# Pool work order in the pipelined feed-forward stage, and the instruction used to separate loop waits from certain Vector and Pool operations in all three stages

A Trainium2 kernel in raw Bass, reviewed for correctness before it was run.

## The reference

~~~python
import numpy as np
import jax
import jax.numpy as jnp
def _softmax(x, axis=-1):
    return jax.nn.softmax(x, axis=axis)
def _gelu(x):
    return jax.nn.gelu(x, approximate=True)
def _silu(x):
    return jax.nn.silu(x)
def _sigmoid(x):
    return jax.nn.sigmoid(x)
def _layernorm(x, axis=-1, eps=1e-05):
    m = jnp.mean(x, axis=axis, keepdims=True)
    v = jnp.var(x, axis=axis, keepdims=True)
    return (x - m) / jnp.sqrt(v + eps)
def _scatter_add(tgt, idx, src, axis=0):
    return tgt.at[idx].add(src)
def _segment_sum(src, seg, n):
    return jax.ops.segment_sum(src, seg, n)
kernel_name = 'mk_xattn_ffn_d1_seqx_r4_3b887f'
def setup_inputs(seed: int=0):
    np.random.seed(seed)
    _w = jnp.asarray
    def _rec_inputs():
        import jax
        import jax.numpy as jnp
        _rk = jax.random.key(seed)
        x = 7.22e-05 + 1 * jax.random.normal(jax.random.fold_in(_rk, 1), (8, 512, 256), jnp.float32)
        _lenS = 512 - jax.random.randint(jax.random.fold_in(_rk, 7), (8,), 0, max(1, 512 // 4) + 1, jnp.int32)
        _lenS2 = 1024 - jax.random.randint(jax.random.fold_in(_rk, 8), (8,), 0, max(1, 1024 // 4) + 1, jnp.int32)
        _ctx_1024P = jax.random.normal(jax.random.fold_in(_rk, 11), (8, 16, 256), jnp.float32)
        _ctx_1024c = jax.random.dirichlet(jax.random.fold_in(_rk, 511), 0.3 * jnp.ones((16,), jnp.float32), (8, 1024))
        _ctx_1024t = jnp.einsum('bsk,bkd->bsd', _ctx_1024c, _ctx_1024P)
        _ctx_1024t = _ctx_1024t * jax.lax.rsqrt(jnp.mean(jnp.square(_ctx_1024t)) + 1e-12) * 0.953939
        ctx_1024 = -1.39393e-06 + 0.999914 * (_ctx_1024t + 0.3 * jax.random.normal(jax.random.fold_in(_rk, 611), (8, 1024, 256), jnp.float32))
        _validS = jnp.arange(512)[None, :] < _lenS[:, None]
        _validS2 = jnp.arange(1024)[None, :] < _lenS2[:, None]
        _causal = jnp.tril(jnp.ones((512, 512), dtype=bool))
        mask_BxS2_bf1 = jnp.ones((8, 1024), dtype=bool)
        return (x, ctx_1024, mask_BxS2_bf1)
    x, ctx_1024, mask_BxS2_bf1 = _rec_inputs()
    def _L0_xattn_setup():
        import jax, jax.numpy as jnp
        import numpy as np
        HEADS = 16
        DIM_HEAD = 64
        SCALE = DIM_HEAD ** (-0.5)
        key = jax.random.key(seed)
        ks = jax.random.split(key, 6)
        B, Nq, Nkv, D = (4, 512, 256, 256)
        inner = HEADS * DIM_HEAD
        return {'x': jax.random.normal(ks[0], (B, Nq, D), dtype=jnp.float32), 'context': jax.random.normal(ks[1], (B, Nkv, D), dtype=jnp.float32), 'mask': jnp.ones((B, Nkv), dtype=bool), 'Wq': jax.random.normal(ks[2], (inner, D), dtype=jnp.float32) * D ** (-0.5), 'Wkv': jax.random.normal(ks[3], (2 * inner, D), dtype=jnp.float32) * D ** (-0.5), 'Wout': jax.random.normal(ks[4], (D, inner), dtype=jnp.float32) * inner ** (-0.5), 'b_out': jnp.zeros((D,), dtype=jnp.float32)}
    _L0_xattn_all = _L0_xattn_setup()
    _L0_xattn_in = {k: v for k, v in _L0_xattn_all.items() if k in ('Wq', 'Wkv', 'Wout', 'b_out')}
    del _L0_xattn_all
    def _L0_ffn_setup():
        import jax, jax.numpy as jnp
        import numpy as np
        LN_EPS = 1e-05
        def layer_norm(x, g, b):
            mu = jnp.mean(x, axis=-1, keepdims=True)
            var = jnp.mean(jnp.square(x - mu), axis=-1, keepdims=True)
            return (x - mu) * jax.lax.rsqrt(var + LN_EPS) * g + b
        def ternary_quant(w):
            scale = 1.0 / jnp.clip(jnp.mean(jnp.abs(w)), 1e-05)
            wq = jnp.clip(jnp.round(w * scale), -1.0, 1.0) / scale
            return w + jax.lax.stop_gradient(wq - w)
        key = jax.random.key(seed)
        ks = jax.random.split(key, 3)
        dim, hidden = (256, 1024)
        B, S = (8, 256)
        x = jax.random.normal(ks[0], (B, S, dim), dtype=jnp.float32)
        w1 = jax.random.normal(ks[1], (hidden, dim), dtype=jnp.float32) * 0.02
        w2 = jax.random.normal(ks[2], (dim, hidden), dtype=jnp.float32) * 0.02
        return {'x': x, 'ln1_g': jnp.ones((dim,), jnp.float32), 'ln1_b': jnp.zeros((dim,), jnp.float32), 'w1': w1, 'b1': jnp.zeros((hidden,), jnp.float32), 'ln2_g': jnp.ones((hidden,), jnp.float32), 'ln2_b': jnp.zeros((hidden,), jnp.float32), 'w2': w2, 'b2': jnp.zeros((dim,), jnp.float32)}
    _L0_ffn_all = _L0_ffn_setup()
    _L0_ffn_in = {k: v for k, v in _L0_ffn_all.items() if k in ('ln1_g', 'ln1_b', 'w1', 'b1', 'ln2_g', 'ln2_b', 'w2', 'b2')}
    del _L0_ffn_all
    return {'x': x, 'ctx_1024': ctx_1024, 'mask_BxS2_bf1': mask_BxS2_bf1, 'L0_xattn_Wq': _L0_xattn_in['Wq'], 'L0_xattn_Wkv': _L0_xattn_in['Wkv'], 'L0_xattn_Wout': _L0_xattn_in['Wout'], 'L0_xattn_b_out': _L0_xattn_in['b_out'], 'L0_ffn_ln1_g': _L0_ffn_in['ln1_g'], 'L0_ffn_ln1_b': _L0_ffn_in['ln1_b'], 'L0_ffn_w1': _L0_ffn_in['w1'], 'L0_ffn_b1': _L0_ffn_in['b1'], 'L0_ffn_ln2_g': _L0_ffn_in['ln2_g'], 'L0_ffn_ln2_b': _L0_ffn_in['ln2_b'], 'L0_ffn_w2': _L0_ffn_in['w2'], 'L0_ffn_b2': _L0_ffn_in['b2']}
def reference(x, ctx_1024, mask_BxS2_bf1, L0_xattn_Wq, L0_xattn_Wkv, L0_xattn_Wout, L0_xattn_b_out, L0_ffn_ln1_g, L0_ffn_ln1_b, L0_ffn_w1, L0_ffn_b1, L0_ffn_ln2_g, L0_ffn_ln2_b, L0_ffn_w2, L0_ffn_b2):
    import jax
    import jax.numpy as jnp
    def _L0_xattn_ref(x, context, mask, Wq, Wkv, Wout, b_out):
        import jax, jax.numpy as jnp
        import numpy as np
        HEADS = 16
        DIM_HEAD = 64
        SCALE = DIM_HEAD ** (-0.5)
        B, Nq, _ = x.shape
        Nkv = context.shape[1]
        q = x @ Wq.T
        kv = context @ Wkv.T
        k, v = jnp.split(kv, 2, axis=-1)
        q = q.reshape(B, Nq, HEADS, DIM_HEAD).transpose(0, 2, 1, 3)
        k = k.reshape(B, Nkv, HEADS, DIM_HEAD).transpose(0, 2, 1, 3)
        v = v.reshape(B, Nkv, HEADS, DIM_HEAD).transpose(0, 2, 1, 3)
        sim = jnp.einsum('bhid,bhjd->bhij', q, k) * SCALE
        max_neg = -jnp.finfo(sim.dtype).max
        sim = jnp.where(mask[:, None, None, :], sim, max_neg)
        attn = jax.nn.softmax(sim, axis=-1)
        out = jnp.einsum('bhij,bhjd->bhid', attn, v)
        out = out.transpose(0, 2, 1, 3).reshape(B, Nq, HEADS * DIM_HEAD)
        return out @ Wout.T + b_out
    def _L0_ffn_ref(x, ln1_g, ln1_b, w1, b1, ln2_g, ln2_b, w2, b2):
        import jax, jax.numpy as jnp
        import numpy as np
        LN_EPS = 1e-05
        def layer_norm(x, g, b):
            mu = jnp.mean(x, axis=-1, keepdims=True)
            var = jnp.mean(jnp.square(x - mu), axis=-1, keepdims=True)
            return (x - mu) * jax.lax.rsqrt(var + LN_EPS) * g + b
        def ternary_quant(w):
            scale = 1.0 / jnp.clip(jnp.mean(jnp.abs(w)), 1e-05)
            wq = jnp.clip(jnp.round(w * scale), -1.0, 1.0) / scale
            return w + jax.lax.stop_gradient(wq - w)
        h = layer_norm(x, ln1_g, ln1_b)
        h = jnp.einsum('bsd,hd->bsh', h, ternary_quant(w1)) + b1
        h = jax.nn.gelu(h, approximate=False)
        h = layer_norm(h, ln2_g, ln2_b)
        out = jnp.einsum('bsh,dh->bsd', h, ternary_quant(w2)) + b2
        return out
    x = x + _L0_xattn_ref(_layernorm(x, axis=-1), ctx_1024, mask_BxS2_bf1, L0_xattn_Wq, L0_xattn_Wkv, L0_xattn_Wout, L0_xattn_b_out)
    x = x + _L0_ffn_ref(_layernorm(x, axis=-1), L0_ffn_ln1_g, L0_ffn_ln1_b, L0_ffn_w1, L0_ffn_b1, L0_ffn_ln2_g, L0_ffn_ln2_b, L0_ffn_w2, L0_ffn_b2)
    return x
_drawn_inputs = setup_inputs
def setup_inputs(seed=0):
    import zlib
    import numpy as np
    out = dict(_drawn_inputs(seed))
    spreads = {'L0_xattn_b_out': (0.0, 0.1),
     'L0_ffn_ln1_g': (1.0, 0.2),
     'L0_ffn_ln1_b': (0.0, 0.1),
     'L0_ffn_b1': (0.0, 0.1),
     'L0_ffn_ln2_g': (1.0, 0.2),
     'L0_ffn_ln2_b': (0.0, 0.1),
     'L0_ffn_b2': (0.0, 0.1)}
    factors = {}
    for name, (base, spread) in spreads.items():
        noise = np.random.default_rng([zlib.crc32(name.encode()), seed]).standard_normal(out[name].shape)
        drawn = base * np.exp(spread * noise) if base else spread * noise
        out[name] = jnp.asarray(drawn.astype(out[name].dtype))
    for name, factor in factors.items():
        out[name] = (out[name] * factor).astype(out[name].dtype)
    return out
~~~

## The kernel before

This version deadlocked:

~~~text
DeadlockException: Deadlock detected!
simulate(): machine quiescent with 70 timeline(s) still parked — deadlock:
  core 0 I-3915: parked on SemWait { wait: SyncWait { sync_type: semaphore, id: 196, ant_name: Some("out_ready"), wait_mode: sem_ge_imm, wait_value: Some(4), wait_reg: None }, receive_overhead_ns: 0 }
  core 0 I-3999: parked on SemWait { wait: SyncWait { sync_type: semaphore, id: 173, ant_name: Some("fvared"), wait_mode: sem_ge_imm, wait_value: Some(4), wait_reg: None }, receive_overhead_ns: 35 }
  core 0 I-4001: parked on DeviceAcquire { device: Engine { engine: Pool, component: WAIT_STAGE }, role: OTHER, parts: DeviceParts { mask: 65535, mode: 0 } }
  core 0 I-4002: parked on DeviceAcquire { device: Engine { engine: Pool, component: WAIT_STAGE }, role: OTHER, parts: DeviceParts { mask: 65535, mode: 0 } }
  core 0 I-4003: parked on DeviceAcquire { device: Engine { engine: Pool, component: WAIT_STAGE }, role: OTHER, parts: DeviceParts { mask: 65535, mode: 0 } }
  core 0 I-4004: parked on DeviceAcquire { device: Engine { engine: Pool, component: WAIT_STAGE }, role: OTHER, parts: DeviceParts { mask: 65535, mode: 0 } }
  core 0 I-4006: parked on DeviceAcquire { device: Engine { engine: Pool, component: WAIT_STAGE }, role: OTHER, parts: DeviceParts { mask: 65535, mode: 0 } }
  core 0 I-4008: parked on DeviceAcquire { device: Engine { engine: Pool, component: WAIT_STAGE }, role: OTHER, parts: DeviceParts { mask: 65535, mode: 0 } }
[cut]
~~~

Parts that the change does not touch are left out, as marked.

~~~python
from contextlib import ExitStack
import concourse.bass as bass
from concourse import mybir
ALU = mybir.AluOpType
ACT = mybir.ActivationFunctionType
AXES = mybir.AxisListType
F32 = mybir.dt.float32
F32R = mybir.dt.float32r
BF16 = mybir.dt.bfloat16
U8 = mybir.dt.uint8
P = 128
B, NQ, NKV, D = 8, 512, 1024, 256
HEADS, DH = 16, 64
QT = NQ // P
DC = D // P
QUAD = 4
QUADS = HEADS // QUAD
STEPS = B * QUADS
SLOTS = QUAD * QT
KC = NKV // P
NH = NKV // 512
HID = 1024
HC = HID // P
EPS = 1e-5
MASKED = 3e38
LARGEST = 3.4e38
T_LAG, PV_LAG, U_LAG = 6, 7, 8
UNITS = {0: ("v", 0, 2), 1: ("v", 0, 3), 2: ("k", 0, 2), 3: ("k", 0, 3), 4: ("q", 0, 2), 5: ("q", 0, 3),
         8: ("o", -1, 0), 9: ("o", -1, 1), 10: ("k", 1, 0), 11: ("k", 1, 1), 12: ("q", 1, 0), 13: ("q", 1, 1),
         14: ("v", 1, 0), 15: ("v", 1, 1)}
PER_QUAD = {"k": 4, "q": 4, "v": 4, "o": 2}
JOBS = {0: [("wo", -1, 0)], 1: [("wo", -1, 1)], 3: [("vs", 0, 0)], 4: [("vs", 0, 1)], 5: [("wk", 1, 0)],
        6: [("ctx", 1, 0)], 7: [("ctx", 1, 1), ("wq", 1, 0)], 8: [("ctx", 1, 2)], 9: [("ctx", 1, 3)],
        10: [("xn", 1, 0)], 11: [("xn", 1, 1)], 12: [("wv", 1, 0)], 13: [("vs", 0, 2)], 14: [("vs", 0, 3)]}
PIECES = {"wo": 2, "wk": 1, "ctx": 4, "wq": 1, "xn": 2, "wv": 1, "vs": 4}
LOADS = [j for s in range(SLOTS) for j in JOBS.get(s, []) if j[0] != "vs"]
RAW = 4
def valid(i, dn):
    return not isinstance(i, int) or 0 <= i + dn < STEPS
def wait(eng, sem, i, per, off):
    if isinstance(i, int) and per * i + off <= 0:
        return
    eng.wait_ge(sem, per * i + off)
def stand_alone(eng, begun):
    eng.wait_ge(begun, 1)
def at_lag(s, lag):
    x = (s - lag) % SLOTS
    return (s - lag) // SLOTS, x // QT, x % QT
def run_loop(eng, body, first, last):
    for i in range(first, 1):
        body(i)
    with eng.Fori(1, STEPS - 1) as i:
        body(i)
    for i in range(STEPS - 1, last + 1):
        body(i)
def normalize_stage(nc, x, b_out, xnT, y):
    with ExitStack() as ctx:
        sb = lambda name, shape, dt=F32: ctx.enter_context(nc.sbuf_tensor(name, shape, dt))
        sem = lambda name: ctx.enter_context(nc.semaphore(name))
# ... lines 60 to 64 left out
        ident = sb("n_ident", [P, P])
        half = sb("n_half", [P, QT])
        stats = sb("n_stats", [P, 2, QT, 6])
        mv = sb("n_mv", [P, 2, QT, 2])
        var = sb("n_var", [P, 2, QT])
        rstd = sb("n_rstd", [P, 2, QT])
        ps = ctx.enter_context(nc.psum_tensor("n_ps", [P, 2, DC, NQ], F32))
        loaded = [sem(f"n_loaded{u}") for u in range(2)]
        bias_in, const, ident0 = sem("n_bias_in"), sem("n_const"), sem("n_ident0")
        stat, aggr, vared, rstded = sem("n_stat"), sem("n_aggr"), sem("n_vared"), sem("n_rstd_s")
        normed, added, turned, copied = sem("n_normed"), sem("n_added"), sem("n_turned"), sem("n_copied")
        stored = [sem(f"n_stored{u}") for u in range(2)]
        steps = B // 2
        with nc.Block() as block:
            @block.sync
            def _(sp):
                sp.dma_start(bout[:], b_out.unsqueeze(0).partition_broadcast(P)).then_inc(bias_in, 16)
                with sp.Fori(0, steps) as i:
                    for u in range(2):
                        sp.wait_ge(normed, 2 * i + u)
                        sp.wait_ge(added, 2 * i + u)
                        src = x[bass.ds(2 * i + u, 1)].rearrange("o (t p) d -> p (o t) d", p=P)
                        sp.dma_start(rows[:, u], src).then_inc(loaded[u], 16)
                for u in range(2):
                    sp.wait_ge(stored[u], 32 * steps)
            @block.gpsimd
            def _(pool):
                pool.memset(half[:], -0.5).then_inc(const, 1)
                pool.memset(ident[:], 0.0).then_inc(ident0, 1)
                pool.wait_ge(ident0, 1)
# ... lines 95 to 98 left out
                with pool.Fori(0, steps) as i:
                    for u in range(2):
                        pool.wait_ge(vared, 2 * i + u + 1)
                        pool.tensor_tensor(rstd[:, u], var[:, u], half[:], ALU.pow).then_inc(rstded, 1)
                        pool.wait_ge(stored[u], 32 * i)
                        for t in range(QT):
                            last = pool.tensor_tensor(yrow[:, u, t], rows[:, u, t], bout[:], ALU.add)
                        last.then_inc(added, 1)
            @block.vector
            def _(dve):
                with dve.Fori(0, steps) as i:
                    for u in range(2):
                        dve.wait_ge(loaded[u], 16 * i + 16)
                        for t in range(QT):
                            last = dve.bn_stats(stats[:, u, t], rows[:, u, t])
                        last.then_inc(stat, 1)
                        dve.wait_ge(stat, 2 * i + u + 1)
                        stand_alone(dve, loaded[0])
                        for t in range(QT):
                            last = dve.bn_aggr(mv[:, u, t], stats[:, u, t])
                        last.then_inc(aggr, 1)
                        dve.wait_ge(aggr, 2 * i + u + 1)
                        dve.tensor_scalar(var[:, u], mv[:, u, :, 1], EPS, None, ALU.add).then_inc(vared, 1)
                        dve.wait_ge(rstded, 2 * i + u + 1)
                        dve.wait_ge(turned, 2 * i + u)
                        for t in range(QT):
                            last = dve.tensor_scalar(xn[:, u, t], rows[:, u, t], mv[:, u, t, 0:1],
                                                     rstd[:, u, t:t + 1], ALU.subtract, ALU.mult)
                        last.then_inc(normed, 1)
            @block.tensor
# ... lines 129 to 152 left out
def attention_stage(nc, ctxT, mask, wq, wk, wv, wo, xnT, y):
    with ExitStack() as ctx:
        sb = lambda name, shape, dt=F32: ctx.enter_context(nc.sbuf_tensor(name, shape, dt))
        sem = lambda name: ctx.enter_context(nc.semaphore(name))
# ... lines 157 to 176 left out
        s_ps = ctx.enter_context(nc.psum_tensor("s_ps", [P, 2, NH, 512], F32))
        t_ps = ctx.enter_context(nc.psum_tensor("t_ps", [P, 2, NQ], F32))
        pv_ps = ctx.enter_context(nc.psum_tensor("pv_ps", [P, NQ], F32))
        m_ps = ctx.enter_context(nc.psum_tensor("m_ps", [P, 512], F32))
        ident0, ident_ready = sem("ident0"), sem("ident_ready")
        loaded = {j: sem(f"loaded_{j[0]}{j[2]}") for j in LOADS}
        split = {k: sem(f"split_{k}") for k in PIECES}
        unit = {k: sem(f"unit_{k}") for k in PER_QUAD}
        unit_hi = {k: sem(f"unit_hi_{k}") for k in "kq"}
        done = {k: sem(f"done_{k}") for k in PER_QUAD}
        k_lo_a = sem("k_lo_a")
        scored, masked, exped = sem("scored"), sem("masked"), sem("exped")
        inverted, normed = sem("inverted"), sem("normed")
        turned, t_hi, t_lo = sem("turned"), sem("t_hi"), sem("t_lo")
        pv = sem("pv")
        u_hi_ready, u_ready = sem("u_hi_ready"), sem("u_ready")
        mask_loaded, bias_ready = sem("mask_loaded"), sem("bias_ready")
        y_loaded, y_stored = sem("y_loaded"), sem("y_stored")
        def unit_before(i, s):
            while True:
                s -= 1
                if isinstance(i, int) and i + s // SLOTS < -1:
                    return None
                if s % SLOTS in UNITS:
                    kind, dn, m = UNITS[s % SLOTS]
                    if valid(i, dn + s // SLOTS):
                        return kind, dn + s // SLOTS, m
        def unit_to_evacuate(s):
            if (s - 1) % SLOTS not in UNITS:
                return None
            kind, dn, m = UNITS[(s - 1) % SLOTS]
# ... lines 208 to 210 left out
        def _(sp):
# ... lines 212 to 215 left out
            def free_buffer(i, p):
                r, before = 0, p - RAW
                while True:
                    if before < 0:
                        r, before = r - 1, max(x for x in range(len(LOADS)) if x % RAW == p % RAW)
                    kind, dn, m = LOADS[before]
                    if isinstance(i, int) and i + r < -1:
                        return
                    if valid(i, dn + r):
# ... lines 225 to 227 left out
            def load(i, p):
# ... lines 229 to 232 left out
                n, dst = i + dn, raw[:, p % RAW]
                arrived = loaded[LOADS[p]]
                if kind == "wo":
                    src = wo[quad(n)].rearrange("o d h n -> d (o h n)")[:, m * 512:(m + 1) * 512]
# ... lines 237 to 262 left out
        def _(pool):
            pool.memset(ident[:], 0.0).then_inc(ident0, 1)
            pool.wait_ge(ident0, 1)
            pool.affine_select(out=ident[:], in_=ident[:], compare_op=ALU.not_equal, fill=1.0, base=0,
                               pattern=[[-1, P]], channel_multiplier=1).then_inc(ident_ready, 1)
            def operands(job):
                kind, _, m = job
# ... lines 270 to 285 left out
            def before_split(i, kind, dn, m):
                if kind == "vs":
# ... lines 288 to 290 left out
                    return
                wait(pool, loaded[kind, dn, m], i, 32 if kind == "wo" else 16, (32 if kind == "wo" else 16) * (dn + 1))
                if kind == "wo" and m == 0:
                    wait(pool, unit["o"], i, 2, 2 * dn)
                if kind == "wk" or (kind == "ctx" and m == 0):
                    wait(pool, unit["k"], i, 4, 4 * dn)
                if kind == "wq" or (kind == "xn" and m == 0):
                    wait(pool, unit["q"], i, 4, 4 * dn)
                if kind == "wv":
                    wait(pool, unit["v"], i, 4, 4 * dn)
            def body(i):
                for s in range(SLOTS):
                    jobs = [j for j in JOBS.get(s, []) if valid(i, j[1])]
                    for kind, dn, m in jobs:
                        before_split(i, kind, dn, m)
                        src, hi, lo = operands((kind, dn, m))
                        stand_alone(pool, ident_ready)
                        pool.tensor_scalar(hi, src, 1.0, 1.0, ALU.mult, ALU.mult).then_inc(split[kind], 1)
                    for kind, dn, m in jobs:
                        src, hi, lo = operands((kind, dn, m))
                        wait(pool, split[kind], i, 2 * PIECES[kind], 2 * (PIECES[kind] * dn + m) + 1)
                        pool.tensor_tensor(lo, src, hi.bitcast(F32), ALU.subtract).then_inc(split[kind], 1)
                    if s == 12 and valid(i, 1):
                        wait(pool, mask_loaded, i, 16, 32)
                        wait(pool, masked, i, SLOTS, 8)
                        stand_alone(pool, ident_ready)
                        pool.tensor_scalar(mask_bias[:, 0], mask_raw[:], -MASKED, MASKED, ALU.mult,
                                           ALU.add).then_inc(bias_ready, 1)
                    if s == 2 and valid(i, 0):
                        wait(pool, masked, i, SLOTS, 0)
                        stand_alone(pool, ident_ready)
                        pool.tensor_scalar(mask_bias[:, 1], mask_raw[:], -MASKED, MASKED, ALU.mult,
                                           ALU.add).then_inc(bias_ready, 1)
                    dn, g, j = at_lag(s, 1)
                    if valid(i, dn):
                        t = QT * g + j
                        wait(pool, inverted, i, SLOTS, SLOTS * dn + t + 1)
                        tile = probs[:, t % (2 * QT)]
                        stand_alone(pool, ident_ready)
                        pool.tensor_scalar(tile, tile, rinv[:, t:t + 1], 1.0, ALU.mult, ALU.mult).then_inc(normed, 1)
            run_loop(pool, body, -1, STEPS)
        @block.tensor
        def _(pe):
            def three(out, hi, lo, hi2, lo2, start, stop):
                pe.matmul(out, hi, hi2, start=start, stop=False)
                pe.matmul(out, hi, lo2, start=False, stop=False)
                return pe.matmul(out, lo, hi2, start=False, stop=stop)
            def project(kind, m):
                if kind == "k":
                    pair, h = m // 2, m % 2
                    cols = slice(pair * P, (pair + 1) * P)
# ... lines 342 to 364 left out
            def transpose_chunk(i, dn, g, j, r):
                c = KC * g + 2 * j + r
                wait(pe, t_lo, i, 32, 32 * dn + c - 1)
                if j == 0 and r == 0:
                    wait(pe, normed, i, SLOTS, SLOTS * dn + QT * (g + 1))
                for t in range(QT):
# ... lines 371 to 387 left out
            def values(i, dn, g, j, turns):
                for r in range(2):
                    c = KC * g + 2 * j + r
                    if not turns:
                        wait(pe, t_lo, i, 32, 32 * dn + c + 1)
                    if j == 0 and r == 0:
                        wait(pe, u_ready, i, 4, 4 * dn + g)
                        wait(pe, split["vs"], i, 8, 2 * (4 * dn + g + 1))
# ... lines 396 to 398 left out
            def ready(i, kind, dn, m):
                if kind == "k":
                    if m == 0:
                        wait(pe, split["wk"], i, 2, 2 * dn + 2)
                    if m < 2:
                        wait(pe, split["ctx"], i, 8, 8 * dn + 4 * (m + 1))
                elif kind == "q" and m == 0:
                    wait(pe, split["wq"], i, 2, 2 * dn + 2)
                    wait(pe, split["xn"], i, 4, 4 * dn + 4)
                elif kind == "v" and m == 0:
                    wait(pe, split["wv"], i, 2, 2 * dn + 2)
                elif kind == "o" and m == 0:
                    wait(pe, split["wo"], i, 4, 4 * dn + 4)
                    wait(pe, u_ready, i, 4, 4 * dn + 4)
            def body(i):
                for s in range(SLOTS):
# ... lines 415 to 425 left out
                    if s in UNITS and valid(i, UNITS[s][1]):
# ... lines 427 to 432 left out
                        project(kind, m).then_inc(unit[kind], 1)
            pe.wait_ge(ident_ready, 1)
            run_loop(pe, body, -1, STEPS)
        @block.scalar
        def _(act):
# ... lines 438 to 459 left out
            def body(i):
                for s in range(SLOTS):
                    du, gu, ju = at_lag(s, U_LAG)
                    if ju == QT - 1 and valid(i, du):
                        wait(act, pv, i, 32, 32 * du + KC * (gu + 1))
                        if gu == 0:
                            wait(act, unit["o"], i, 2, 2 * du)
                        act.activation(u_hi[:, gu], pv_ps[:], ACT.Copy).then_inc(u_hi_ready, 1)
                    todo = unit_to_evacuate(s)
                    if todo and valid(i, todo[1]):
                        evacuate(i, *todo)
                    dt, gt, jt = at_lag(s, T_LAG)
# ... lines 472 to 485 left out
        def _(dve):
            def evacuate(i, kind, dn, m):
# ... lines 488 to 502 left out
                elif kind == "o":
# ... lines 504 to 506 left out
                    dst = y_sb[:, 2 * m:2 * m + 2].rearrange("p t d -> p (t d)")
                    dve.tensor_tensor(dst, m_ps[:], dst, ALU.add).then_inc(done["o"], 1)
            def chunk_lo(i, dn, g, j, r):
                c = KC * g + 2 * j + r
# ... lines 511 to 513 left out
            def body(i):
                for s in range(SLOTS):
                    du, gu, ju = at_lag(s, U_LAG)
                    if ju == QT - 1 and valid(i, du):
                        wait(dve, u_hi_ready, i, 4, 4 * du + gu + 1)
                        dve.tensor_tensor(u_lo[:, gu], pv_ps[:], u_hi[:, gu].bitcast(F32),
                                          ALU.subtract).then_inc(u_ready, 1)
                    todo = unit_to_evacuate(s)
                    if todo and valid(i, todo[1]):
                        evacuate(i, *todo)
                    dt, gt, jt = at_lag(s, T_LAG)
                    if valid(i, dt):
                        chunk_lo(i, dt, gt, jt, 0)
                    if valid(i, 0):
                        wait(dve, scored, i, SLOTS, s + 1)
                        if s == 0:
                            wait(dve, bias_ready, i, 2, 1)
                        if s == 8:
                            wait(dve, bias_ready, i, 2, 2)
                        stand_alone(dve, ident_ready)
                        tile = s_ps[:, s % 2]
                        bias = mask_bias[:, s // 8].rearrange("p (h k) -> p h k", h=NH)
                        dve.tensor_tensor_reduce(out=tile, in0=tile, in1=bias, scale=1.0, scalar=LARGEST,
                                                 op0=ALU.add, op1=ALU.min,
                                                 accum_out=low[:, s:s + 1]).then_inc(masked, 1)
                    de, ge, je = at_lag(s, 1)
                    if valid(i, de):
                        t = QT * ge + je
                        wait(dve, exped, i, SLOTS, SLOTS * de + t + 1)
                        dve.reciprocal(rinv[:, t:t + 1], rowsum[:, t:t + 1]).then_inc(inverted, 1)
                    if valid(i, dt):
                        chunk_lo(i, dt, gt, jt, 1)
            run_loop(dve, body, -1, STEPS)
TILES = 2 * QT
PAIRS = B // 2
STATS_LAG, TURN_LAG, SPLIT_LAG, DOWN_LAG, OUT_LAG = 1, 2, 3, 4, 5
def feedforward_stage(nc, w1T, w2T, g1, n1, b1, g2, n2, b2, y, out):
    with ExitStack() as ctx:
        sb = lambda name, shape, dt=F32: ctx.enter_context(nc.sbuf_tensor(name, shape, dt))
        sem = lambda name: ctx.enter_context(nc.semaphore(name))
# ... lines 554 to 556 left out
        abs_part, w_scale, w_mean = sb("abs_part", [P, 2]), sb("w_scale", [P, 2]), sb("w_mean", [P, 2])
        ones, ident, half = sb("ones_f", [P, P]), sb("ident_f", [P, P]), sb("half_f", [P, QT])
        g1_sb, n1_sb = sb("g1_sb", [P, DC]), sb("n1_sb", [P, DC])
        g2_sb, n2_sb = sb("g2_sb", [P, HC]), sb("n2_sb", [P, HC])
        b1_sb, b2_sb = sb("b1_sb", [P, HID]), sb("b2_sb", [P, D])
        y_in, yb = sb("y_in", [P, 2, QT, D]), sb("yb", [P, 2, QT, D])
        z, hn = sb("z", [P, QT, D]), sb("hn", [P, QT, D])
        ht, ht_hi, ht_lo = sb("ht", [P, DC, NQ]), sb("ht_hi", [P, 2, DC, NQ], F32R), sb("ht_lo", [P, 2, DC, NQ], F32R)
# ... lines 565 to 569 left out
        gstats, gmv = sb("gstats", [P, 2, 2, 6]), sb("gmv", [P, 2, 2])
        gvar, grstd, gbias = sb("gvar", [P, 2]), sb("grstd", [P, 2]), sb("gbias", [P, 2])
        out_sb = sb("out_sb", [P, 2, QT, D])
        f_ps = ctx.enter_context(nc.psum_tensor("f_ps", [P, 2, HID], F32))
        g_ps = ctx.enter_context(nc.psum_tensor("g_ps", [P, HC, P], F32))
        h_ps = ctx.enter_context(nc.psum_tensor("h_ps", [P, 512], F32))
        o_ps = ctx.enter_context(nc.psum_tensor("o_ps", [P, 512], F32))
        w_in, vec_in, y_in_s = sem("w_in"), sem("vec_in"), [sem("y_in_s0"), sem("y_in_s1")]
        ident0, const, absed, summed = sem("f_ident0"), sem("f_const"), sem("absed"), sem("summed")
        prep, ternary = sem("prep"), sem("ternary")
        fstat, faggr, fvared, frstded = sem("fstat"), sem("faggr"), sem("fvared"), sem("frstded")
        z_ready, hn_ready, yb_ready = sem("z_ready"), sem("hn_ready"), sem("yb_ready")
        h_turned, h_taken, h_hi, h_lo = sem("h_turned"), sem("h_taken"), sem("h_hi"), sem("h_lo")
        up, pre_ready, gelued = sem("up"), sem("pre_ready"), sem("gelued")
        gstat, gaggr, gvared, grstded, gbiased = (sem(x) for x in ("gstat", "gaggr", "gvared", "grstded", "gbiased"))
        gn_ready, g_turned, gt_ready, g_hi, g_lo = (sem(x) for x in ("gn_ready", "g_turned", "gt_ready", "g_hi", "g_lo"))
        down, out_ready, out_stored = sem("down"), sem("out_ready"), [sem("out_stored0"), sem("out_stored1")]
        def tile_ok(i, s, lag):
            return not isinstance(i, int) or 0 <= TILES * i + s - lag < B * QT
        def front_ok(i, s):
            return not isinstance(i, int) or 0 <= 2 * i + s // QT + 1 < B
        def loop(eng, body):
            body(-1)
            body(0)
            with eng.Fori(1, PAIRS - 1) as i:
                body(i)
            body(PAIRS - 1)
            body(PAIRS)
        block = ctx.enter_context(nc.Block())
        @block.sync
        def _(sp):
            sp.dma_start(w1_raw[:], w1T).then_inc(w_in, 16)
            sp.dma_start(w2_raw[:], w2T).then_inc(w_in, 16)
            for dst, src in ((g1_sb, g1), (n1_sb, n1), (g2_sb, g2), (n2_sb, n2)):
                sp.dma_start(dst[:], src).then_inc(vec_in, 16)
            for dst, src in ((b1_sb, b1), (b2_sb, b2)):
                sp.dma_start(dst[:], src.unsqueeze(0).partition_broadcast(P)).then_inc(vec_in, 16)
            def body(i):
                for s in range(0, TILES, QT):
                    u = (s // QT + 1) % 2
                    n = s // QT + 1
                    if front_ok(i, s):
                        wait(sp, z_ready, i, 2, n - 1)
                        wait(sp, yb_ready, i, 2, n - 1)
                        b = 2 * i + n
                        src = y[b:b + 1] if isinstance(i, int) else y[bass.ds(b, 1)]
                        sp.dma_start(y_in[:, u], src.rearrange("o p t d -> p (o t) d")).then_inc(y_in_s[u], 16)
                    u = (s // QT + 1) % 2
                    if tile_ok(i, s, QT):
                        wait(sp, out_ready, i, TILES, s)
                        b = 2 * i + s // QT - 1
                        dst = out[b:b + 1] if isinstance(i, int) else out[bass.ds(b, 1)]
# ... lines 622 to 627 left out
        def _(pool):
            pool.memset(half[:], -0.5).then_inc(const, 1)
            pool.memset(ones[:], 1.0).then_inc(const, 1)
            pool.memset(ident[:], 0.0).then_inc(ident0, 1)
            pool.wait_ge(ident0, 1)
            pool.affine_select(out=ident[:], in_=ident[:], compare_op=ALU.not_equal, fill=1.0, base=0,
                               pattern=[[-1, P]], channel_multiplier=1).then_inc(const, 1)
            pool.wait_ge(const, 3)
            pool.wait_ge(vec_in, 96)
            def body(i):
                for s in range(TILES):
                    u, n = (s // QT + 1) % 2, s // QT + 1
                    if front_ok(i, s):
                        if s % QT == 0 or s % QT == 1:
                            e = s % QT
                            wait(pool, fvared, i, 4, 2 * n + e + 1)
                            pool.tensor_tensor(frstd[:, e], fvar[:, e], half[:], ALU.pow).then_inc(frstded, 1)
                        if s % QT == 1:
                            wait(pool, y_in_s[u], i, 16, 16 * (n // 2 + 1))
                            wait(pool, out_ready, i, TILES, QT * (n - 1))
                            for t in range(QT):
                                last = pool.tensor_tensor(yb[:, u, t], y_in[:, u, t], b2_sb[:], ALU.add)
                            last.then_inc(yb_ready, 1)
                    if tile_ok(i, s, STATS_LAG):
                        r = (s - STATS_LAG) % 2
                        wait(pool, gvared, i, TILES, s - STATS_LAG + 1)
                        pool.tensor_tensor(grstd[:, r:r + 1], gvar[:, r:r + 1], half[:, 0:1],
                                           ALU.pow).then_inc(grstded, 1)
                    if tile_ok(i, s, SPLIT_LAG):
                        r = (s - SPLIT_LAG) % 2
                        wait(pool, g_hi, i, TILES, s - SPLIT_LAG + 1)
                        pool.tensor_tensor(gt_lo[:, r], gt[:, r], gt_hi[:, r].bitcast(F32), ALU.subtract)\
                            .then_inc(g_lo, 1)
                    if front_ok(i, s) and s % QT == QT - 1:
                        for c in range(DC):
                            wait(pool, h_hi, i, 4, 2 * n + c + 1)
                            pool.tensor_tensor(ht_lo[:, u, c], ht[:, c], ht_hi[:, u, c].bitcast(F32),
                                               ALU.subtract).then_inc(h_lo, 1)
            loop(pool, body)
        @block.tensor
        def _(pe):
            pe.wait_ge(const, 3)
            for w in range(2):
                pe.wait_ge(absed, w + 1)
                pe.matmul(h_ps[:, w:w + 1], ones[:], abs_part[:, w:w + 1], start=True, stop=True).then_inc(summed, 1)
            pe.wait_ge(ternary, 2)
            def turn_h(i, s, c):
                u, n = (s // QT + 1) % 2, s // QT + 1
# ... lines 676 to 680 left out
            def body(i):
                for s in range(TILES):
                    u = s // QT % 2
                    if front_ok(i, s) and s % QT == QT - 1:
                        turn_h(i, s, 0)
                    if tile_ok(i, s, TURN_LAG):
                        r = (s - TURN_LAG) % 2
                        wait(pe, gn_ready, i, TILES, s - TURN_LAG + 1)
# ... lines 689 to 691 left out
                        last.then_inc(g_turned, 1)
                    if tile_ok(i, s, 0):
                        if s % QT == 0:
                            wait(pe, h_lo, i, 4, 2 * (s // QT) + 2)
                        wait(pe, pre_ready, i, TILES, s - 1)
                        rows = slice(s % QT * P, (s % QT + 1) * P)
                        for c in range(DC):
                            for part in (ht_hi, ht_lo):
                                for h in range(2):
                                    last = pe.matmul(f_ps[:, s % 2, h * 512:(h + 1) * 512], part[:, u, c, rows],
                                                     t1[:, c, h * 512:(h + 1) * 512],
                                                     start=c == 0 and part is ht_hi, stop=c == DC - 1 and part is ht_lo)
                        last.then_inc(up, 1)
                    if tile_ok(i, s, DOWN_LAG):
                        r = (s - DOWN_LAG) % 2
                        wait(pe, g_lo, i, TILES, s - DOWN_LAG + 1)
                        wait(pe, out_ready, i, TILES, s - DOWN_LAG)
                        for c in range(HC):
                            pe.matmul(o_ps[:, 0:D], gt_hi[:, r, c], t2[:, c], start=c == 0, stop=False)
                            last = pe.matmul(o_ps[:, 0:D], gt_lo[:, r, c], t2[:, c], start=False, stop=c == HC - 1)
                        last.then_inc(down, 1)
                    if front_ok(i, s) and s % QT == QT - 1:
                        turn_h(i, s, 1)
            loop(pe, body)
        @block.scalar
        def _(act):
# ... lines 718 to 721 left out
            def body(i):
                for s in range(TILES):
                    if tile_ok(i, s, STATS_LAG):
                        r = (s - STATS_LAG) % 2
                        wait(act, gbiased, i, TILES, s - STATS_LAG + 1)
                        wait(act, g_turned, i, TILES, s - STATS_LAG - 1)
                        act.activation(gn[:, r], act_out[:, r], ACT.Identity, bias=gbias[:, r:r + 1],
                                       scale=grstd[:, r:r + 1]).then_inc(gn_ready, 1)
                    if tile_ok(i, s, TURN_LAG):
                        r = (s - TURN_LAG) % 2
                        wait(act, g_turned, i, TILES, s - TURN_LAG + 1)
# ... lines 733 to 736 left out
                        last.then_inc(gt_ready, 1)
                    if tile_ok(i, s, 0):
                        wait(act, pre_ready, i, TILES, s + 1)
                        act.activation(act_out[:, s % 2], pre[:, s % 2], ACT.Gelu).then_inc(gelued, 1)
                    if front_ok(i, s) and s % QT == QT - 1:
                        n = s // QT + 1
                        for c in range(DC):
# ... lines 744 to 749 left out
        def _(dve):
# ... lines 751 to 759 left out
            for w, (src, t) in enumerate(((w1_raw, t1), (w2_raw, t2))):
                scale = w_scale[:, w:w + 1]
                then(dve.tensor_scalar(above[:], src[:], scale, 0.5, ALU.mult, ALU.is_gt))
                then(dve.tensor_scalar(below[:], src[:], scale, -0.5, ALU.mult, ALU.is_lt))
                dve.tensor_tensor(t[:].rearrange("p c n -> p (c n)"), above[:], below[:], ALU.subtract)\
                    .then_inc(ternary, 1)
                dve.wait_ge(ternary, w + 1)
            dve.wait_ge(vec_in, 96)
            def statistics(i, rows, e, n):
                for t in range(QT):
                    last = dve.bn_stats(fstats[:, t], rows[:, t])
                last.then_inc(fstat, 1)
                wait(dve, fstat, i, 4, 2 * n + e + 1)
                stand_alone(dve, ternary)
                for t in range(QT):
                    last = dve.bn_aggr(fmv[:, e, t], fstats[:, t])
                last.then_inc(faggr, 1)
                wait(dve, faggr, i, 4, 2 * n + e + 1)
                dve.tensor_scalar(fvar[:, e], fmv[:, e, :, 1], EPS, None, ALU.add).then_inc(fvared, 1)
            def normalize(dst, rows, e):
                for t in range(QT):
                    last = dve.tensor_scalar(dst[:, t], rows[:, t], fmv[:, e, t, 0:1], frstd[:, e, t:t + 1],
                                             ALU.subtract, ALU.mult)
                return last
            def front(i, s):
                u, n = (s // QT + 1) % 2, s // QT + 1
                if s % QT == 0:
                    wait(dve, y_in_s[u], i, 16, 16 * (n // 2 + 1))
                    statistics(i, y_in[:, u], 0, n)
                elif s % QT == 1:
                    wait(dve, frstded, i, 4, 2 * n + 1)
                    normalize(z, y_in[:, u], 0).then_inc(z_ready, 1)
                    wait(dve, z_ready, i, 2, n + 1)
                    statistics(i, z, 1, n)
# ... lines 794 to 802 left out
            def body(i):
                for s in range(TILES):
                    if tile_ok(i, s, OUT_LAG):
                        x = (s - OUT_LAG) % TILES
                        u, t = x // QT % 2, x % QT
                        wait(dve, down, i, TILES, s - OUT_LAG + 1)
                        if t == 0:
                            b = (s - OUT_LAG) // QT
                            wait(dve, out_stored[u], i, 16, 16 * (b // 2))
                            wait(dve, yb_ready, i, 2, b + 1)
                        dve.scalar_tensor_tensor(out_sb[:, u, t], o_ps[:, 0:D], w_mean[:, 1:2], yb[:, u, t],
                                                 ALU.mult, ALU.add).then_inc(out_ready, 1)
                    if tile_ok(i, s, SPLIT_LAG):
                        r = (s - SPLIT_LAG) % 2
                        wait(dve, gt_ready, i, TILES, s - SPLIT_LAG + 1)
                        wait(dve, down, i, TILES, s - SPLIT_LAG - 1)
                        dve.tensor_copy(gt_hi[:, r], gt[:, r]).then_inc(g_hi, 1)
                    if tile_ok(i, s, STATS_LAG):
                        r = (s - STATS_LAG) % 2
                        k = s - STATS_LAG + 1
                        wait(dve, gelued, i, TILES, k)
                        for h in range(2):
                            last = dve.bn_stats(gstats[:, r, h], act_out[:, r, h * 512:(h + 1) * 512])
                        last.then_inc(gstat, 1)
                        wait(dve, gstat, i, TILES, k)
                        stand_alone(dve, ternary)
                        dve.bn_aggr(gmv[:, r], gstats[:, r]).then_inc(gaggr, 1)
                        wait(dve, gaggr, i, TILES, k)
                        dve.tensor_scalar(gvar[:, r:r + 1], gmv[:, r, 1:2], EPS, None, ALU.add).then_inc(gvared, 1)
                    if tile_ok(i, s, 0):
                        wait(dve, up, i, TILES, s + 1)
                        wait(dve, gelued, i, TILES, s - 1)
                        dve.scalar_tensor_tensor(pre[:, s % 2], f_ps[:, s % 2], w_mean[:, 0:1], b1_sb[:],
                                                 ALU.mult, ALU.add).then_inc(pre_ready, 1)
                    if tile_ok(i, s, STATS_LAG):
                        wait(dve, grstded, i, TILES, k)
                        dve.scalar_tensor_tensor(gbias[:, r:r + 1], gmv[:, r, 0:1], -1.0, grstd[:, r:r + 1],
                                                 ALU.mult, ALU.mult).then_inc(gbiased, 1)
                    if front_ok(i, s):
                        front(i, s)
            loop(dve, body)
def build(nc, x, ctxT, mask, wq, wk, wv, wo, b_out, g1, n1, w1T, b1, g2, n2, w2T, b2, out):
    xnT = nc.dram_tensor("xn_scratch", (B, P, DC, NQ), F32, kind="Internal").ap()
    y = nc.dram_tensor("y_scratch", (B, P, QT, D), F32, kind="Internal").ap()
# ... lines 847 to 876 left out
def kernel(**inputs):
# ... lines 878 to 882 left out
    for name, a in lay_out(inputs).items():
        a = np.ascontiguousarray(a)
        arrays[f"in_{name}"] = a
        args.append(nc.dram_tensor(f"in_{name}", a.shape, mybir.dt.from_np(a.dtype), kind="ExternalInput").ap())
    args.append(nc.dram_tensor("out", (B, NQ, D), F32, kind="ExternalOutput").ap())
# ... lines 888 to 891 left out
~~~

## The change

The feed-forward stage should now run to its end: Pool computes the reciprocal deviation of the hidden layer-norm first in each slot, then that of the incoming batch. The residual-plus-bias tile `yb` is built one batch later, in the slot group of the batch that will consume it. `stand_alone` now puts a semaphore increment on a counter of its own between a loop-dependent wait and the operation behind it, in place of a second wait that was already satisfied. The arithmetic is unchanged.

~~~diff
--- before.py
+++ after.py
@@ -40,10 +40,10 @@
 def wait(eng, sem, i, per, off):
     if isinstance(i, int) and per * i + off <= 0:
         return
     eng.wait_ge(sem, per * i + off)
-def stand_alone(eng, begun):
-    eng.wait_ge(begun, 1)
+def stand_alone(eng, passed):
+    eng.sem_inc(passed, 1)
 def at_lag(s, lag):
     x = (s - lag) % SLOTS
     return (s - lag) // SLOTS, x // QT, x % QT
 def run_loop(eng, body, first, last):
@@ -73,8 +73,9 @@
         bias_in, const, ident0 = sem("n_bias_in"), sem("n_const"), sem("n_ident0")
         stat, aggr, vared, rstded = sem("n_stat"), sem("n_aggr"), sem("n_vared"), sem("n_rstd_s")
         normed, added, turned, copied = sem("n_normed"), sem("n_added"), sem("n_turned"), sem("n_copied")
         stored = [sem(f"n_stored{u}") for u in range(2)]
+        passed = sem("n_passed")
         steps = B // 2
         with nc.Block() as block:
             @block.sync
             def _(sp):
@@ -112,9 +113,9 @@
                         for t in range(QT):
                             last = dve.bn_stats(stats[:, u, t], rows[:, u, t])
                         last.then_inc(stat, 1)
                         dve.wait_ge(stat, 2 * i + u + 1)
-                        stand_alone(dve, loaded[0])
+                        stand_alone(dve, passed)
                         for t in range(QT):
                             last = dve.bn_aggr(mv[:, u, t], stats[:, u, t])
                         last.then_inc(aggr, 1)
                         dve.wait_ge(aggr, 2 * i + u + 1)
@@ -191,8 +192,9 @@
         pv = sem("pv")
         u_hi_ready, u_ready = sem("u_hi_ready"), sem("u_ready")
         mask_loaded, bias_ready = sem("mask_loaded"), sem("bias_ready")
         y_loaded, y_stored = sem("y_loaded"), sem("y_stored")
+        passed_dve, passed_pool = sem("passed_dve"), sem("passed_pool")
         def unit_before(i, s):
             while True:
                 s -= 1
                 if isinstance(i, int) and i + s // SLOTS < -1:
@@ -303,31 +305,31 @@
                     jobs = [j for j in JOBS.get(s, []) if valid(i, j[1])]
                     for kind, dn, m in jobs:
                         before_split(i, kind, dn, m)
                         src, hi, lo = operands((kind, dn, m))
-                        stand_alone(pool, ident_ready)
+                        stand_alone(pool, passed_pool)
                         pool.tensor_scalar(hi, src, 1.0, 1.0, ALU.mult, ALU.mult).then_inc(split[kind], 1)
                     for kind, dn, m in jobs:
                         src, hi, lo = operands((kind, dn, m))
                         wait(pool, split[kind], i, 2 * PIECES[kind], 2 * (PIECES[kind] * dn + m) + 1)
                         pool.tensor_tensor(lo, src, hi.bitcast(F32), ALU.subtract).then_inc(split[kind], 1)
                     if s == 12 and valid(i, 1):
                         wait(pool, mask_loaded, i, 16, 32)
                         wait(pool, masked, i, SLOTS, 8)
-                        stand_alone(pool, ident_ready)
+                        stand_alone(pool, passed_pool)
                         pool.tensor_scalar(mask_bias[:, 0], mask_raw[:], -MASKED, MASKED, ALU.mult,
                                            ALU.add).then_inc(bias_ready, 1)
                     if s == 2 and valid(i, 0):
                         wait(pool, masked, i, SLOTS, 0)
-                        stand_alone(pool, ident_ready)
+                        stand_alone(pool, passed_pool)
                         pool.tensor_scalar(mask_bias[:, 1], mask_raw[:], -MASKED, MASKED, ALU.mult,
                                            ALU.add).then_inc(bias_ready, 1)
                     dn, g, j = at_lag(s, 1)
                     if valid(i, dn):
                         t = QT * g + j
                         wait(pool, inverted, i, SLOTS, SLOTS * dn + t + 1)
                         tile = probs[:, t % (2 * QT)]
-                        stand_alone(pool, ident_ready)
+                        stand_alone(pool, passed_pool)
                         pool.tensor_scalar(tile, tile, rinv[:, t:t + 1], 1.0, ALU.mult, ALU.mult).then_inc(normed, 1)
             run_loop(pool, body, -1, STEPS)
         @block.tensor
         def _(pe):
@@ -529,9 +531,9 @@
                         if s == 0:
                             wait(dve, bias_ready, i, 2, 1)
                         if s == 8:
                             wait(dve, bias_ready, i, 2, 2)
-                        stand_alone(dve, ident_ready)
+                        stand_alone(dve, passed_dve)
                         tile = s_ps[:, s % 2]
                         bias = mask_bias[:, s // 8].rearrange("p (h k) -> p h k", h=NH)
                         dve.tensor_tensor_reduce(out=tile, in0=tile, in1=bias, scale=1.0, scalar=LARGEST,
                                                  op0=ALU.add, op1=ALU.min,
@@ -583,8 +585,9 @@
         up, pre_ready, gelued = sem("up"), sem("pre_ready"), sem("gelued")
         gstat, gaggr, gvared, grstded, gbiased = (sem(x) for x in ("gstat", "gaggr", "gvared", "grstded", "gbiased"))
         gn_ready, g_turned, gt_ready, g_hi, g_lo = (sem(x) for x in ("gn_ready", "g_turned", "gt_ready", "g_hi", "g_lo"))
         down, out_ready, out_stored = sem("down"), sem("out_ready"), [sem("out_stored0"), sem("out_stored1")]
+        passed = sem("f_passed")
         def tile_ok(i, s, lag):
             return not isinstance(i, int) or 0 <= TILES * i + s - lag < B * QT
         def front_ok(i, s):
             return not isinstance(i, int) or 0 <= 2 * i + s // QT + 1 < B
@@ -636,24 +639,25 @@
             pool.wait_ge(vec_in, 96)
             def body(i):
                 for s in range(TILES):
                     u, n = (s // QT + 1) % 2, s // QT + 1
+                    if tile_ok(i, s, STATS_LAG):
+                        r = (s - STATS_LAG) % 2
+                        wait(pool, gvared, i, TILES, s - STATS_LAG + 1)
+                        pool.tensor_tensor(grstd[:, r:r + 1], gvar[:, r:r + 1], half[:, 0:1],
+                                           ALU.pow).then_inc(grstded, 1)
                     if front_ok(i, s):
                         if s % QT == 0 or s % QT == 1:
                             e = s % QT
                             wait(pool, fvared, i, 4, 2 * n + e + 1)
                             pool.tensor_tensor(frstd[:, e], fvar[:, e], half[:], ALU.pow).then_inc(frstded, 1)
-                        if s % QT == 1:
-                            wait(pool, y_in_s[u], i, 16, 16 * (n // 2 + 1))
-                            wait(pool, out_ready, i, TILES, QT * (n - 1))
-                            for t in range(QT):
-                                last = pool.tensor_tensor(yb[:, u, t], y_in[:, u, t], b2_sb[:], ALU.add)
-                            last.then_inc(yb_ready, 1)
-                    if tile_ok(i, s, STATS_LAG):
-                        r = (s - STATS_LAG) % 2
-                        wait(pool, gvared, i, TILES, s - STATS_LAG + 1)
-                        pool.tensor_tensor(grstd[:, r:r + 1], gvar[:, r:r + 1], half[:, 0:1],
-                                           ALU.pow).then_inc(grstded, 1)
+                    if s % QT == 1 and tile_ok(i, s, 1):
+                        v = s // QT
+                        wait(pool, y_in_s[v], i, 16, 16)
+                        wait(pool, out_ready, i, TILES, QT * (v - 1))
+                        for t in range(QT):
+                            last = pool.tensor_tensor(yb[:, v, t], y_in[:, v, t], b2_sb[:], ALU.add)
+                        last.then_inc(yb_ready, 1)
                     if tile_ok(i, s, SPLIT_LAG):
                         r = (s - SPLIT_LAG) % 2
                         wait(pool, g_hi, i, TILES, s - SPLIT_LAG + 1)
                         pool.tensor_tensor(gt_lo[:, r], gt[:, r], gt_hi[:, r].bitcast(F32), ALU.subtract)\
@@ -769,9 +773,9 @@
                 for t in range(QT):
                     last = dve.bn_stats(fstats[:, t], rows[:, t])
                 last.then_inc(fstat, 1)
                 wait(dve, fstat, i, 4, 2 * n + e + 1)
-                stand_alone(dve, ternary)
+                stand_alone(dve, passed)
                 for t in range(QT):
                     last = dve.bn_aggr(fmv[:, e, t], fstats[:, t])
                 last.then_inc(faggr, 1)
                 wait(dve, faggr, i, 4, 2 * n + e + 1)
@@ -824,9 +828,9 @@
                         for h in range(2):
                             last = dve.bn_stats(gstats[:, r, h], act_out[:, r, h * 512:(h + 1) * 512])
                         last.then_inc(gstat, 1)
                         wait(dve, gstat, i, TILES, k)
-                        stand_alone(dve, ternary)
+                        stand_alone(dve, passed)
                         dve.bn_aggr(gmv[:, r], gstats[:, r]).then_inc(gaggr, 1)
                         wait(dve, gaggr, i, TILES, k)
                         dve.tensor_scalar(gvar[:, r:r + 1], gmv[:, r, 1:2], EPS, None, ALU.add).then_inc(gvared, 1)
                     if tile_ok(i, s, 0):
~~~

## The check

The check is the build for the chip, then a run in the instruction-level simulator with its race detector on. The run must end, and the outputs must be finite and agree with the reference within bounds. The ways it can end:

A. it passes
B. a data race: two accesses to the same memory (SBUF, PSUM or DRAM) that nothing orders, a PSUM bank conflict among them
C. a semaphore race: a wait that different increments can meet, or an increment or clear that is not ordered with a wait and can change what the wait sees
D. deadlock or hang: instructions wait on each other for ever, whether the build finds the cycle, the simulator stops, or the run times out
E. NaN or inf turns up in an output or on the way
F. wrong values: finite, but they differ from the reference by more than the check allows
G. a read of memory that was never written or still holds another tile's data, or an access out of bounds
H. the build refuses the kernel: no space, an operand or instruction that the hardware rules do not allow, or a check of the builder such as low-precision accumulation
I. the chip stops the program with an error

## The review, before the run

**Old cycle.** In slot s, Vector runs: out, split, statistics (`gvared`), `pre`, wait `grstded`, `gbias`, `front` (`fvared`). Pool used to wait for `fvared` before it produced `grstd`. Vector's `front` sits behind `wait(dve, grstded, ...)`, which matches the parked `fvared >= 4`. Pool now serves `gvared` first, so the two engines follow the same order.

**Remaining waits, by absolute slot.**
- Pool's `g_hi` for tile s-3 comes from Vector in slot s, early in its body.
- Vector's `down` for tile s-5 comes from PE slot s-1. That needs `g_lo` from Pool slot s-2 and `out_ready` for tile s-6 from Vector slot s-1.
- ACT needs `gbiased` for tile s-1 from Vector slot s. PE needs `gn_ready` for tile s-2 from ACT slot s-1.
- SP waits for `out_ready >= 4b` (Vector slot 4b+4, first operation), then loads batch b+2. Vector's `front` needs that batch at the end of the same slot, so this is a stall and not a cycle.

**Moved `yb`.** `tile_ok(i, s, 1)` with s in {1, 5} holds exactly for i = 0..3, so batches 0..7 are each built once.
- Batch b = 2i+v uses buffer v. `wait(pool, y_in_s[v], i, 16, 16)` gives 16(b//2+1), the right load count. Batch 7 waits for 64, the fourth load.
- `wait(pool, out_ready, i, TILES, QT * (v - 1))` gives 4(b-1), so all of batch b-2, the previous user of `yb[v]`, has been read. The last of those tiles is output in Vector slot 4b, before Pool's slot 4b+1.
- Vector first needs `yb_ready >= b+1` in slot 4b+5.
- SP overwrites `y_in` with batch b+2 only after `z_ready >= b+1` and `yb_ready >= b+1`. The later Pool read stays protected, and `y_in_s[v]` cannot run past the awaited value.
- Batch 0 is loaded without waits. Batch 2 needs `yb_ready >= 1`, which comes from Pool slot 1. No start-up cycle.

**`stand_alone`.** The preceding wait still blocks the in-order queue, now ahead of `eng.sem_inc(passed, 1)`. The removed waits carried no data order. `loaded[0] >= 1` followed a full load wait, `ternary` had already reached 2, and Vector does not read the attention `ident`.
- Each new semaphore has one incrementing engine and no waiter; attention uses two, `passed_dve` and `passed_pool`.
- Totals are 8, 512, 1056 and 48. The 1056 is 33 per step over 32 steps, close to the 1024 that `pv` already reaches.
- The Trainium skill's overview gives 256 semaphores per core. The old trace shows `out_ready` at id 196, so a few more fit.

**Other feed-forward reuse.**
- `grstd[r]` and `gbias[r]`: rewriting follows `gelued` for tile s-1, which follows ACT's `gn` read of tile s-3.
- `act_out`: Gelu for tile s waits for `pre_ready`, which follows Vector's `bn_stats` of tile s-2.
- `pre` and `f_ps`: `gelued >= s-1` and `pre_ready >= s-1` free the second-previous tile.
- `gt_hi` and `gt_lo`: the wait on `down` covers tile s-5.
- PSUM: `f_ps` 4 banks, `g_ps` 2, `h_ps` 1, `o_ps` 1, eight in all. The Trainium skill's PSUM page warns of collisions per bank and quadrant; the visible hand-offs are guarded.
- Same-engine read-after-write on Vector is guarded by `gstat`, `gaggr`, `fstat`, `faggr` and `z_ready`, which the skill's Vector page requires.

**Numerics.** The ternary thresholds are strict at 0.5, which agrees with round-half-even. The ternary weights are exact, and the activations keep both hi and lo parts. The layer-norms use population variance plus EPS.

**Least trust.** Feed-forward slots after the old stall have never run, and some of their lines are not shown (the `h_hi` path, the `gt` evacuation). Attention values have never been compared with the reference. The `sem_inc` builder call is new here.

A 0.64, B 0.08, C 0.05, D 0.06, E 0.02, F 0.08, G 0.01, H 0.05, I 0.01

Forecast: A

## The result

The version passed the check.

## Why

**The earlier run decides the ordering question.** In the old Pool body, `wait(pool, fvared, i, 4, 2 * n + e + 1)` stood above `wait(pool, gvared, ...)` and the `pow` that increments `grstded`. In the Vector body, `gvared` comes first, then `wait(dve, grstded, i, TILES, k)`, then `front(i, s)`, which increments `fvared`.

Take i = 0, s = 1. There n = 1 and e = 1, so Pool waits for 2 + 1 + 1 = 4, which matches the parked `fvared` wait of value 4. Vector in the same slot waits for `grstded >= 1`. Pool would supply that only after its `fvared` wait, and Vector would supply the fourth `fvared` only after its `grstded` wait. The other printed Pool instructions are parked on WAIT_STAGE, which fits a queue stopped behind that wait.

The `out_ready >= 4` wait is most simply SP's store wait at i = 0, s = 4, which is a consequence and not part of the loop. The new Pool body serves `gvared` first, so both engines follow one order.

**Moving `yb` removed a second cycle.** The old block waited for `out_ready` with `QT * (n - 1)`. At i = 0, s = 5 that is 4.
- The fourth `out_ready` is tile 3 on Vector, which needs `down >= 4`.
- PE reaches that only after `g_lo >= 4`.
- Pool increments `g_lo` for tile 3 at s = 6, after its own wait at s = 5.

Swapping the two `pow` operations alone would have met this next (not run).

**The new numbers.** For batch b = 2i + v, `wait(pool, out_ready, i, TILES, QT * (v - 1))` is 4(b - 1).
- The last tile needed is 4b - 5, output in Vector slot 4b. Pool asks in slot 4b + 1.
- With `v` in place of `v - 1` it would ask for tile 4b - 1, whose `g_lo` Pool makes in slot 4b + 2, so Pool would block itself (not run).
- With `v - 2` this wait by itself would no longer cover batch b - 2. Pool's `gvared` wait in the same slot would still order the reuse: Vector raises `gvared` there after its `down` wait, and PE raises that `down` after waiting for `out_ready >= 4b - 4` (not run).

**`y_in` is now read later.** SP's unchanged `wait(sp, yb_ready, i, 2, n - 1)` asks for b + 1 before it loads batch b + 2 into the same half. Pool supplies this in slot 4b + 1, and Vector needs the new rows in slot 4b + 4. With a value one lower, the load of batch 2 could overlap Pool's read of batch 0 (not run); later loads also stand behind SP's own `out_ready` wait for its previous store.

**The increments.** `eng.sem_inc(passed, 1)` goes to `n_passed`, `passed_dve`, `passed_pool` and `f_passed`. Each has one incrementing engine and no waiter. Aimed at `gstat` instead, the extra increments would let a later `wait(dve, gstat, i, TILES, k)` pass before its `bn_stats` had finished (not run). The waits it replaces ordered no data that the printed code shows: waits at least as strong on `loaded[0]` and `ternary` stand earlier in Vector's queue, and the operations behind the `ident_ready` waits do not read `ident`.

**Not settled.** No run has one half of the change without the other, so nothing shows whether the `stand_alone` edit was needed. The pass gives no margin on values.

## On a chip

Nothing shown runs this version on a chip. By the code, no one waits on the new `passed` counters, so correctness rests on the loop wait ahead of `eng.sem_inc(passed, 1)` holding back the operation behind it; the simulator accepted that, and a chip run would have to confirm it. The accuracy of the chip's own `ACT.Gelu` and `ALU.pow`, and the speed, are also open, and for these nothing shown decides.

## The review in hindsight

The deciding step was placing both queues side by side: "Pool now serves `gvared` first, so the two engines follow the same order." The check that followed, of the main remaining waits by absolute slot, found no new cycle. The `yb` arithmetic, 4(b-1) against Vector slot 4b, was also right.

One real gap: the review checked the moved `yb` in its new place. It did not work the old wait `QT * (n - 1)` at i = 0, s = 5, which asks for a tile whose `g_lo` Pool makes one slot later. That second cycle is why the move was needed as well as the swap, and seeing it would have shown how little room the new wait has on that side.

The forecast held back most on `sem_inc`, on unshown lines and on attention values; the pass shows that none of these failed the check.

## What to carry to other kernels

When a deadlock is repaired by reordering one engine's queue, write both engines' waits and increments for one slot in code order and check that they now agree. Then look for the next cycle behind the first: a run that stops early says nothing about later waits in the same queue. When a read moves later, recheck the wait that lets its source be overwritten and the wait that lets its destination be reused, each with real counts. An increment added only to separate instructions belongs on a semaphore that nobody waits on.
